# A change to a kernel

A Trainium2 kernel in Tile. Each change is traced through the code before it is run; then its result is given, and at the end why.

## The inputs

From the reference program:

~~~python
kernel_name = 'mk_decoder_postln_d4_seqx_r8_b645d0'
~~~

The reference program's inputs, by name, type and shape:

~~~text
x: float32 [4, 512, 128]
ctx_1024: float32 [4, 154, 128]
mask_BxSxS2_ik1: int32 [4, 512, 154]
mask_Bx1xSxS2_bk1: bool [4, 1, 512, 154]
L0_attn_Wq: float32 [128, 128]
L0_attn_bq: float32 [128]
L0_attn_Wk: float32 [128, 128]
L0_attn_bk: float32 [128]
L0_attn_Wv: float32 [128, 128]
L0_attn_bv: float32 [128]
L0_attn_Wo: float32 [128, 128]
L0_attn_bo: float32 [128]
L0_xattn_Wq: float32 [128, 128]
L0_xattn_bq: float32 [128]
L0_xattn_Wk: float32 [128, 128]
L0_xattn_bk: float32 [128]
L0_xattn_Wv: float32 [128, 128]
L0_xattn_bv: float32 [128]
L0_xattn_gamma: float32 [128]
L0_xattn_beta: float32 [128]
L0_ffn_w1_w: float32 [512, 128]
L0_ffn_w1_s: float32 [512]
L0_ffn_w2_w: float32 [512, 128]
L0_ffn_w2_s: float32 [512]
L0_ffn_h1_w: float32 [512, 512]
L0_ffn_h1_s: float32 [512]
L0_ffn_h2_w: float32 [512, 512]
L0_ffn_h2_s: float32 [512]
L0_ffn_w3_w: float32 [128, 512]
L0_ffn_w3_s: float32 [128]
L1_attn_W_in: float32 [128, 512]
L1_attn_conv_w: float32 [256, 4]
L1_attn_conv_b: float32 [256]
L1_attn_W_x: float32 [256, 40]
L1_attn_W_dt: float32 [8, 256]
L1_attn_b_dt: float32 [256]
L1_attn_A_log: float32 [256, 16]
L1_attn_D: float32 [256]
L1_attn_W_out: float32 [256, 128]
L1_xattn_Wq: float32 [128, 128]
L1_xattn_bq: float32 [128]
L1_xattn_Wk: float32 [128, 128]
L1_xattn_bk: float32 [128]
L1_xattn_Wv: float32 [128, 128]
L1_xattn_bv: float32 [128]
L1_xattn_Wo: float32 [128, 128]
L1_xattn_bo: float32 [128]
L1_ffn_w_q: float32 [128, 512]
L1_ffn_w_k: float32 [128, 512]
L1_ffn_w_gate: float32 [128, 64]
L1_ffn_value_experts: float32 [8, 8, 128, 64]
L1_ffn_output_experts: float32 [8, 8, 64, 128]
L2_attn_w_q: float32 [128, 1024]
L2_attn_w_kv: float32 [128, 1024]
L2_attn_w_o: float32 [1024, 128]
L2_attn_k_weights: float32 [1, 16, 1, 64]
L2_xattn_Wq: float32 [128, 128]
L2_xattn_bq: float32 [128]
L2_xattn_Wk: float32 [128, 128]
L2_xattn_bk: float32 [128]
L2_xattn_Wv: float32 [128, 128]
L2_xattn_bv: float32 [128]
L2_xattn_Wo: float32 [128, 128]
L2_xattn_bo: float32 [128]
L2_ffn_dw_kernel: float32 [128, 1, 3]
L2_ffn_dw_bias: float32 [128]
L2_ffn_pw_w: float32 [128, 128]
L2_ffn_pw_b: float32 [128]
L2_ffn_router_w: float32 [8, 128]
L2_ffn_router_b: float32 [8]
L2_ffn_expert_w: float32 [8, 128, 128]
L2_ffn_expert_b: float32 [8, 128]
L2_ffn_out_w: float32 [128, 128]
L2_ffn_out_b: float32 [128]
L2_ffn_norm_w: float32 [128]
L2_ffn_ff_down_w: float32 [32, 128]
L2_ffn_ff_down_b: float32 [32]
L2_ffn_ff_up_w: float32 [128, 32]
L2_ffn_ff_up_b: float32 [128]
L3_attn_W_down: float32 [128, 128]
L3_attn_tokeys: float32 [16, 8, 8]
L3_attn_toqueries: float32 [16, 8, 8]
L3_attn_tovalues: float32 [16, 8, 8]
L3_attn_W_unify: float32 [128, 128]
L3_attn_b_unify: float32 [128]
L3_xattn_Wq: float32 [128, 128]
L3_xattn_Wk: float32 [128, 128]
L3_xattn_Wv: float32 [128, 128]
L3_xattn_Wo: float32 [128, 128]
L3_ffn_shared_gate: float32 [128, 352]
L3_ffn_shared_up: float32 [128, 352]
L3_ffn_shared_down: float32 [352, 128]
L3_ffn_routed_gate: float32 [7, 128, 352]
L3_ffn_routed_up: float32 [7, 128, 352]
L3_ffn_routed_down: float32 [7, 352, 128]
L3_ffn_Wr: float32 [128, 7]
L3_ffn_routing_bias: float32 [7]
~~~

## The kernel

This version passes the check below. Parts that the changes do not touch are left out, as marked.

~~~python
# ... lines 1 to 5 stand in the diff
from concourse import mybir
from concourse._compat import with_exitstack
from concourse.masks import make_causal_mask, make_identity
F32 = mybir.dt.float32
BF16 = mybir.dt.bfloat16
U8 = mybir.dt.uint8
I32 = mybir.dt.int32
AF = mybir.ActivationFunctionType
ALU = mybir.AluOpType
AX = mybir.AxisListType
PE, ACT = mybir.EngineType.PE, mybir.EngineType.Activation
DVE, POOL = mybir.EngineType.DVE, mybir.EngineType.Pool
P = 128
B, S, D = 4, 512, 128
NT = S // P
H, DK = 16, 8
KC = 154
KR = KC - P
# ... lines 24 to 31 left out
def _rows(v):
    v = np.asarray(v).reshape(1, -1)
    return np.broadcast_to(v, (P, v.shape[1]))
def _cols(v):
    return np.asarray(v).reshape(-1, P).T
def _fold(w):
    w = np.asarray(w)
    return w.reshape(-1, P, w.shape[1]).transpose(1, 0, 2).reshape(P, -1)
def _tall(w):
    w = np.asarray(w)
    out = np.zeros((P, w.shape[1]), w.dtype)
    out[: w.shape[0]] = w
    return out
# ... lines 45 to 60 stand in the diff
    for h in range(H):
        out[h, :, h, :] = t[h].T
    return out.reshape(P, P)
def _rope_tables():
    freq = np.exp(np.arange(0, D, 2, dtype=np.float32) * np.float32(-np.log(10000.0) / D))
    ang = np.arange(S, dtype=np.float32)[:, None] * freq[None, :]
    return _fold(np.cos(ang).astype(np.float32)), _fold(np.sin(ang).astype(np.float32))
def _layer_params(name, p):
    if name == "L0_attn":
# ... lines 70 to 84 stand in the diff
            out |= dict(bo=_rows(p["bo"]))
        if "gamma" in p:
            out |= dict(gamma=_rows(p["gamma"]), beta=_rows(p["beta"]))
        return out
    if name == "L0_ffn":
        return dict(
            w1=p["w1_w"].T, w2=p["w2_w"].T, s1=_cols(p["w1_s"]), s2=_cols(p["w2_s"]),
            h1=_fold(p["h1_w"].T), h1s=_cols(p["h1_s"]), h2=_fold(p["h2_w"].T), h2s=_cols(p["h2_s"]),
            w3=_fold(p["w3_w"].T), s3=_rows(p["w3_s"]),
# ... lines 94 to 96 left out
        for at in (0, 64, 96):
# ... lines 98 to 108 left out
        return dict(wq=p["w_q"], wk=p["w_k"], wg=p["w_gate"], ve=ve, oe=oe)
    if name in ("L1_ffn", "L2_attn"):
        return dict(wq=p["w_q"], wkv=p["w_kv"], kw=_cols(p["k_weights"]), wo=_fold(p["w_o"]))
    if name == "L2_ffn":
        return dict(
            dwk=p["dw_kernel"].reshape(P, 3), dwb=_cols(p["dw_bias"]), pw=p["pw_w"].T, pwb=_cols(p["pw_b"]),
            rw=p["router_w"].T, rb=_rows(p["router_b"]),
            ew=p["expert_w"].transpose(2, 0, 1).reshape(P, -1), eb=_rows(p["expert_b"]),
            ow=p["out_w"].T, ob=_rows(p["out_b"]), nw=_rows(p["norm_w"]),
            dn=p["ff_down_w"].T, dnb=_tall(p["ff_down_b"].reshape(-1, 1)), up=_tall(p["ff_up_w"].T),
            upb=_rows(p["ff_up_b"]),
        )
# ... lines 121 to 127 stand in the diff
        gate = np.concatenate([p["shared_gate"][None], p["routed_gate"]]).transpose(1, 0, 2).reshape(P, -1)
        up = np.concatenate([p["shared_up"][None], p["routed_up"]]).transpose(1, 0, 2).reshape(P, -1)
        dn = np.concatenate([p["shared_down"][None], p["routed_down"]])
        full = np.zeros((8, 3 * P, P), dn.dtype)
        full[:, : dn.shape[1]] = dn
        dn = full.reshape(8, 3, P, P).transpose(2, 0, 1, 3).reshape(P, -1)
        return dict(wr=p["Wr"], rb=_rows(p["routing_bias"]), gate=gate, up=up, dn=dn)
# ... lines 135 to 142 left out
def decoder_kernel(ctx: ExitStack, tc: tile.TileContext, x, ctxT, mask1, mask3, packs, offsets, out, layers):
    nc = tc.nc
    PSUM = bass.MemoryType.PSUM
    const = ctx.enter_context(tc.tile_pool(name="const", bufs=1))
# ... lines 147 to 152 stand in the diff
            return
        if "close" in bank:
            bank.pop("close").close()
        stack = bank["close"] = ExitStack()
        bank["top"] = top
        for name in top:
            bank[name] = stack.enter_context(tc.tile_pool(name=f"ps_{name}", bufs=1, space=PSUM))
    for name, bufs in (("s", 2), ("y", 1), ("v", 1)):
        bank[name] = ctx.enter_context(tc.tile_pool(name=f"ps_{name}", bufs=bufs, space=PSUM))
    ctx.callback(lambda: bank["close"].close())
    def next_of(kind):
        names = ring[kind]
        n = turns[names] = turns.get(names, -1) + 1
        return names[n % len(names)]
    def psum2(name):
        at = next_of("s")
        return bank[at].tile([P, 2, 512], F32, tag=at, name=name)
    def psum_pair(name):
        at = next_of("p")
        if at == "yv":
# ... lines 173 to 180 stand in the diff
        return bank[at].tile([P, 512], dtype, tag=at, name=name)
    def psum_v(name, at="v"):
        return bank[at].tile([P, 512], F32, tag=at, name=name)
    xres = xpool.tile([P, B * NT, D], F32, tag="x", name="x_in")
    def load_x(b):
        nc.sync.dma_start(xres[:, b * NT : (b + 1) * NT, :], x[b].rearrange("(t p) d -> p t d", p=P))
    weights = {}
    def load_weights(i):
        name = layers[i]
# ... lines 190 to 202 stand in the diff
    mk3 = const.tile([P, B * NT, KC], U8, name="mk3")
    mk1 = const.tile([P, B * NT, KC], U8, name="mk1")
    nc.sync.dma_start(ctx_sb, ctxT.rearrange("b d k -> d b k"))
    nc.sync.dma_start(mk3, mask3.rearrange("b o (t p) k -> p (b o t) k", p=P))
    def load_mask1(side):
        with tc.tile_pool(name="mask_raw", bufs=1, side=side) as mp:
            raw = mp.tile([P, B * NT, KC], I32, name="raw")
            nc.sync.dma_start(raw, mask1.rearrange("b (t p) k -> p (b t) k", p=P))
            yield
            nc.vector.tensor_scalar(mk1, raw, 0.0, None, ALU.is_equal)
    ctx.enter_context(tc.manual_schedule(engines={PE, ACT, DVE, POOL}))
    ident = const.tile([P, P], F32, name="ident")
# ... lines 215 to 222 stand in the diff
    for e in range(8):
# ... lines 224 to 235 stand in the diff
    diagl = const.tile([P, 4], F32, name="diagl")
    nc.vector.tensor_reduce(diagl, ident.rearrange("p (g k) -> p g k", g=4)[:, :, :KR], AX.X, ALU.max)
    turn = [0]
    def evacuate(dst, src):
        turn[0] ^= 1
        if turn[0]:
            nc.scalar.copy(dst, src)
        else:
            nc.vector.tensor_copy(dst, src)
    def ln_stats(ys, n, tag):
        mv = small.tile([P, n, 2], F32, tag=f"mv{tag}", name=f"mv{tag}")
        for t in range(n):
            st = small.tile([P, 6], F32, tag="st", name="st")
# ... lines 249 to 266 left out
    def with_bias(b, rows, pool, cur, bufs=1):
        xs = cur["x"][:, b * NT : (b + 1) * NT, :]
        xb = pool.tile([P, NT, D], F32, tag="xb", name="xb", bufs=bufs)
        nc.gpsimd.tensor_tensor(xb, xs, rows[:, None, :].to_broadcast([P, NT, D]), ALU.add)
        return xb
    READY, TAIL, PIECE = "ready", "tail", "piece"
    class Room:
        def __init__(self, name, side):
            self.name, self.side, self.open = name, side, []
        def take(self, kind, bufs=2):
            stack = ExitStack()
            self.open.append(stack)
            return stack.enter_context(tc.tile_pool(name=f"{self.name}_{kind}", bufs=bufs, side=self.side))
# ... lines 280 to 308 stand in the diff
        return avs
    def divided(avs, o, j):
        pt = psum_a("pto")
        for qt in range(NT):
            nc.tensor.transpose(pt[:, qt * P : (qt + 1) * P], avs[:, qt * P : (qt + 1) * P], ident)
        ptv = pt.rearrange("p (t g k) -> p t g k", t=NT, g=4)
        rec = small.tile([P, NT, 4], F32, tag="rec", name="rec")
        nc.vector.reciprocal(rec, ptv[:, :, :, DK])
        nc.vector.tensor_tensor(
            o[:, :, 4 * j : 4 * j + 4, :], ptv[:, :, :, :DK], rec[:, :, :, None].to_broadcast([P, NT, 4, DK]), ALU.mult
        )
    def out_pieces(b, o, w, keep, cur, new, last, split=False):
# ... lines 321 to 340 left out
    def finish_pieces(b, ys, new, last, split=False):
# ... lines 342 to 354 left out
    class Agenda(dict):
# ... lines 356 to 359 left out
        def first(self, step, pieces):
            for i, f in enumerate(pieces):
                self.setdefault(step + i, []).insert(0, f)
        def run(self, step):
            for f in self.pop(step, []):
                f()
        def rest(self):
            while self:
                for f in self.pop(min(self)):
# ... lines 369 to 397 stand in the diff
            def values():
                pv = psum_a("pv")
                for kt in range(NT):
                    nc.tensor.matmul(
                        pv[:, kt * P : (kt + 1) * P], lhsT=src[:, kt * P : (kt + 1) * P], rhs=w["wv"],
                        start=True, stop=True,
                    )
                pvv = pv.rearrange("p (t h d) -> p t h d", t=NT, h=H)
                if "bv" in w:
                    bv = w["bv"].rearrange("p (h d) -> p h d", h=H)[:, None, :, :].to_broadcast([P, NT, H, DK])
                    nc.vector.tensor_tensor(m["v"][:, :, :, :DK], pvv, bv, ALU.add)
# ... lines 409 to 441 stand in the diff
            b, j = divmod(n, 4)
# ... lines 443 to 453 stand in the diff
                for r, st in enumerate(sts):
                    pT = work[0].tile([P, S], F32, tag="pT", name="pT", bufs=12)
                    nc.scalar.activation(pT, st, AF.Exp)
                    weights_of[s, 2 * gp + r] = pT
            return exps
        def sums(s, h):
            n, kt = divmod(s, NT)
            b, j = divmod(n, 4)
            m = made[b]
            if kt == 0 and h == 0:
                m["av"] = psum_v("av")
            part = slice(256 * h, 256 * h + 256)
            for g in range(4):
                nc.tensor.matmul(
                    m["av"][32 * g : 32 * g + 32, part], lhsT=m["v"][:, kt, 4 * j + g, :],
                    rhs=weights_of[s, g][:, part], start=(kt == 0 and h == 0), stop=(kt == NT - 1),
                    skip_group_check=True,
# ... lines 471 to 473 left out
            for g in range(4):
                weights_of.pop((s, g))
            if kt == NT - 1:
                avs = copied(m["av"], keep)
                at = s + LAG + 1
# ... lines 479 to 485 stand in the diff
        def step(s):
            a, v = s + LEAD, s - LAG
            for h in range(2):
                red = first(a, h) if a < steps else None
                exps = second(s, 1 - h) if 0 <= s < steps else None
                if red:
                    red()
                if exps:
# ... lines 494 to 508 stand in the diff
        for s in range(-LEAD, 0):
            step(s)
            yield PIECE
            for f in agenda.pop(s, []):
                f()
                yield PIECE
# ... lines 515 to 521 stand in the diff
            agenda.run(s)
            yield PIECE
        room.leave(2)
        yield TAIL
        yield from agenda.rest()
# ... lines 527 to 547 left out
    def l3_attn(w, cur, new, last, room):
        keep, pool = room.take("keep"), room.take("early")
        def source(b):
            xd = pool.tile([P, S], F32, tag="xd", name="xd", bufs=1)
            def down():
                pd = psum_a("xd")
                nc.tensor.matmul(pd, lhsT=w["wd"], rhs=cur["xT"][:, b, :], start=True, stop=True)
                evacuate(xd, pd)
            return xd, [down]
        yield from self_attention(w, source, DK ** -0.25, DK ** -0.25, room, keep, pool, cur, new, last)
# ... lines 558 to 572 stand in the diff
        def masks(b):
            bt = slice(b * NT, (b + 1) * NT)
            mq = pool.tile([P, NT, KC], BF16, tag="mq", name="mq")
            nc.vector.tensor_scalar(mq, mask[:, bt, :], 0.0, MASKED, ALU.not_equal, ALU.mult)
# ... lines 577 to 580 left out
            def turn_over(dst, of):
# ... lines 582 to 584 left out
                evacuate(dst, pt)
            def leftover():
                nc.gpsimd.memset(ml, 0.0)
                nc.gpsimd.tensor_copy(ml[:, :, :, :KR], mq[:, :, None, P:].to_broadcast([P, NT, 4, KR]))
            return [
                lambda: (turn_over(mT, lambda t: mq[:, t, :P]), leftover()),
                lambda: turn_over(mlT, lambda t: ml[:, t].rearrange("p g k -> p (g k)")),
            ]
        def prepare(b):
# ... lines 594 to 622 stand in the diff
                nc.tensor.matmul(pv[:, :P], lhsT=cb[:, :P], rhs=w["wv"], start=True, stop=True)
                for g in range(4):
                    nc.tensor.matmul(
                        pv[32 * g : 32 * g + KR, P : 2 * P], lhsT=cb[:, P:KC], rhs=w["wv"], start=True, stop=True,
                        skip_group_check=True,
                    )
                pm = pv[:, :P].rearrange("p (h d) -> p h d", d=DK)
                if "bv" in w:
                    nc.vector.tensor_tensor(m["v"][:, 0, :, :DK], pm, w["bv"].rearrange("p (h d) -> p h d", d=DK), ALU.add)
                else:
                    nc.vector.tensor_copy(m["v"][:, 0, :, :DK], pm)
                for g in range(4):
                    rows = slice(32 * g, 32 * g + KR)
                    of = pv[rows, P : 2 * P].rearrange("p (j g d) -> p j g d", g=4, d=DK)[:, :, g, :]
                    to = m["v2"][rows, :, g, :DK]
                    if "bv" in w:
                        bv = w["bv"][rows, :].rearrange("p (j g d) -> p j g d", g=4, d=DK)[:, :, g, :]
                        nc.vector.tensor_tensor(to, of, bv, ALU.add)
                    else:
# ... lines 642 to 649 stand in the diff
            scs, sts = [], []
            if a is not None:
                ma, ja = made[a // 4], a % 4
                for qp in range(2):
                    sc = psum2("scx")[:, :, : 2 * KC].rearrange("p r (i k) -> p r i k", k=KC)
                    scs.append(sc)
                    if mask is not None:
                        for r in range(2):
                            nc.tensor.matmul(
                                sc[:, r], lhsT=identb, rhs=ma["mq"][:, 2 * qp : 2 * qp + 2, :], start=True,
                                stop=False, skip_group_check=True,
                            )
            if n is not None:
                mn, jn = made[n // 4], n % 4
                sts = [psum_a("stx") for r in range(2)]
                if mask is not None:
                    for st in sts:
                        nc.tensor.matmul(st, lhsT=identb, rhs=mn["mT"], start=True, stop=False, skip_group_check=True)
# ... lines 668 to 689 stand in the diff
                pT = work[0].tile([P, S], F32, tag="pTx", name="pTx", bufs=8)
                nc.scalar.activation(pT, st, AF.Exp)
                weights_of[n, 2 * (1 - gp) + r] = pT
        def left(n):
            b, j = divmod(n, 4)
            m = made[b]
# ... lines 696 to 705 stand in the diff
        def sums(n):
            b, j = divmod(n, 4)
            av = made[b]["av"] = psum_v("avx")
            for g in range(4):
                nc.tensor.matmul(
                    av[32 * g : 32 * g + 32, :], lhsT=made[b]["v"][:, 0, 4 * j + g, :], rhs=weights_of.pop((n, g)),
                    start=True, stop=False, skip_group_check=True,
                )
        def more_sums(n):
# ... lines 715 to 735 left out
            if j == 3:
# ... lines 737 to 743 left out
                def outer():
                    applied(ys, zt, NT, *stats)
                    nc.gpsimd.tensor_tensor(ys, ys, w["gamma"][:, None, :].to_broadcast([P, NT, D]), ALU.mult)
                    nc.gpsimd.tensor_tensor(ys, ys, w["beta"][:, None, :].to_broadcast([P, NT, D]), ALU.add)
                    nc.gpsimd.tensor_tensor(ys, ys, xs, ALU.add)
                agenda.add(n + 2, [inner, outer] + finish_pieces(b, ys, new, last, split=True))
        def step(n):
            a = n + 2 if n + 2 < units else None
            now = n if 0 <= n < units else None
            half(a, now, 0)
# ... lines 754 to 760 stand in the diff
                yield PIECE
            half(a, now, 1)
            if 0 <= n - 1 < units:
# ... lines 764 to 769 stand in the diff
        yield PIECE
        for n in range(-2, 0):
            yield from step(n)
        yield READY
        work.append(room.take("work"))
        for n in range(units + 1):
            if n % 4 == 0 and n // 4 + 1 < B:
                (agenda.first if n else agenda.add)(n, prepare(n // 4 + 1))
            yield from step(n)
# ... lines 779 to 785 left out
        return cross_attention(w, cur, new, last, room, 1.0, shuffled=True)
# ... lines 787 to 801 left out
    class Causal:
# ... lines 803 to 805 left out
        def __init__(self, pool, room):
            self.ap, self.room, self.work = pool, room, None
            self.mask = pool.tile([P, P], BF16, name="cmaskb", bufs=1)
            make_causal_mask(nc, self.mask, MASKED)
            self.nm = {}
            self.pr = {}
            self.pT = {}
        def scores(self, u, part, q, k):
            sc = psum2("scc")
            for i, (qt, at) in enumerate(self.PARTS[part]):
                n = (qt + 1) * P
                for r in range(2):
                    rows = slice(64 * r, 64 * r + 64)
                    nc.tensor.matmul(
                        sc[:, r, at : at + n], lhsT=q[rows, qt * P : n], rhs=k[rows, :n], start=(i == 0), stop=False,
                        skip_group_check=True,
                    )
            for qt, at in self.PARTS[part]:
                for r in range(2):
                    nc.tensor.matmul(
                        sc[:, r, at + qt * P : at + (qt + 1) * P], lhsT=identb, rhs=self.mask, start=False, stop=True,
                        skip_group_check=True,
                    )
            nt = len(self.PARTS[part])
            nm = small.tile([P, 2, 2], F32, tag=f"nm{part}", name="nm")
# ... lines 831 to 833 left out
            def maxima():
                for i, (qt, at) in enumerate(self.PARTS[part]):
                    nc.vector.tensor_reduce(nm[:, i, :], sc[:, :, at : at + (qt + 1) * P], AX.X, ALU.max, negate=True)
            def exps():
                for i, (qt, at) in enumerate(self.PARTS[part]):
                    to = at + (qt + 1) * P
# ... lines 840 to 852 left out
        def turned(self, u, part):
            pt = psum2("ptc")
            for p in range(3):
                for kt, at in self.KEYS[part]:
                    for r in range(2):
                        for qt, of in sorted(self.PARTS[p]):
                            if qt >= kt:
                                to, lo = at + (qt - kt) * P, of + kt * P
# ... lines 861 to 867 left out
        def products(self, u, part, av, v, end=False):
            for kt, at in self.KEYS[part]:
                n = S - kt * P
                for r in range(2):
                    nc.tensor.matmul(
                        av[64 * r : 64 * r + 64, kt * P :], lhsT=v[:, kt, 64 * r : 64 * r + 64],
                        rhs=self.pT[u, part][:, r, at : at + n], start=(kt == 0), stop=end,
                        skip_group_check=True,
                    )
    def l1_ffn(w, cur, new, last, room):
        NH, NE, DH, NC = 8, 8, 64, 4
# ... lines 879 to 881 left out
        made, gates, yTs, oTs, gTs, waiting = {}, {}, {}, {}, {}, []
# ... lines 883 to 894 left out
        def gate(b):
            src = state_T[:, b, :]
# ... lines 897 to 913 left out
            def split():
                rest = gm.rearrange("p (t c r) e -> p t c (r e)", t=NT, c=NC)
                left = pool.tile([P, NT, NC, 2 * NE], F32, tag="left", name="left", bufs=1)
                for i in range(3):
                    part = pb[:, :, :, i, :]
# ... lines 919 to 932 left out
        def queries_keys(u):
            b, c = divmod(u, NC)
            src, cols = state_T[:, b, :], slice(c * P, (c + 1) * P)
# ... lines 936 to 944 left out
        def values(u, t):
            b, c = divmod(u, NC)
            src = state_T[:, b, :]
            ps = psum2("psve")
            for r in range(2):
                h = 2 * c + r
                nc.tensor.matmul(
                    ps[:, r, :], lhsT=src[:, t * P : (t + 1) * P], rhs=w["ve"][:, h * 512 : (h + 1) * 512],
                    start=True, stop=True,
                )
            tmp = pool.tile([P, 2, NE, DH], F32, tag="vtmp", name="vtmp")
            nc.vector.tensor_tensor(
                tmp, ps.rearrange("p r (e k) -> p r e k", e=NE),
                gates[b][0][:, t, 2 * c : 2 * c + 2, :, None].to_broadcast([P, 2, NE, DH]), ALU.mult,
            )
            of = nc.gpsimd if u else nc.vector
            of.tensor_tensor(tmp[:, :, :4], tmp[:, :, :4], tmp[:, :, 4:], ALU.add)
            of.tensor_tensor(tmp[:, :, :2], tmp[:, :, :2], tmp[:, :, 2:4], ALU.add)
            of.tensor_tensor(
                made[u][2][:, t, :].rearrange("p (r k) -> p r k", r=2), tmp[:, :, 0], tmp[:, :, 1], ALU.add
            )
        def gated(u, ee):
            b, c = divmod(u, NC)
            rows = slice(64 * (c % 2), 64 * (c % 2) + 64)
# ... lines 969 to 978 left out
        def project_next():
            if waiting and (len(waiting) > 1 or waiting[0] == (units - 1, 3)):
                project(*waiting.pop(0))
# ... lines 982 to 1103 left out
    def l2_attn(w, cur, new, last, room):
# ... lines 1105 to 1111 left out
        made, ypo, oTs = {}, {}, {}
        agenda = Agenda()
        state_x, state_T = cur["x"], cur["xT"]
        def queries_keys(u):
            b, c = divmod(u, NC)
            src, cols = state_T[:, b, :], slice(c * P, (c + 1) * P)
# ... lines 1118 to 1125 left out
        def values(u):
            b, c = divmod(u, NC)
            src, cols = state_T[:, b, :], slice(c * P, (c + 1) * P)
            ps = psum_t("psv")
            for t in range(NT):
                nc.tensor.matmul(
                    ps[:, t * P : (t + 1) * P], lhsT=src[:, t * P : (t + 1) * P], rhs=w["wkv"][:, cols],
                    start=True, stop=True,
                )
            v = pool.tile([P, NT, P], F32, tag="v", name="v", bufs=3)
            made[u].append(v)
            nc.vector.tensor_copy(v, ps.rearrange("p (t d) -> p t d", t=NT))
# ... lines 1138 to 1247 left out
        def hidden(b, of, to, wt, ws, tag, oo, rs=(0, 1), later=None):
# ... lines 1249 to 1290 left out
        mask = load_mask1("right" if room.side == "left" else "left")
# ... lines 1292 to 1333 left out
    def l2_ffn(w, cur, new, last, room):
        NE, HID = 8, 32
        steps = B * NT
        keep, pool = room.take("keep"), room.take("early")
        made, agenda, state_T = {}, Agenda(), cur["xT"]
# ... lines 1339 to 1431 left out
        def ends(b):
# ... lines 1433 to 1445 left out
            def scaled():
                for t in range(NT):
                    nc.vector.scalar_tensor_tensor(
                        hn[:, t, :], hp[:, t, :], ms[:, t : t + 1], w["nw"], ALU.mult, ALU.mult
                    )
                nc.gpsimd.tensor_tensor(xb, xb, hn, ALU.add)
# ... lines 1452 to 1486 left out
    def l3_ffn(w, cur, new, last, room):
        NE, HID, NCH = 8, 352, 3
# ... lines 1489 to 1493 left out
        def routed(b):
            src = xT[:, b, :]
# ... lines 1496 to 1523 left out
        def gated(b, e, c):
            src = xT[:, b, :]
# ... lines 1526 to 1567 left out
        steps = B * NE * NCH
# ... lines 1569 to 1588 left out
    def l1_attn(w, cur, new, last, room):
        NS, R, NQ = 16, 8, 2
        steps = NS // NQ
# ... lines 1592 to 1608 left out
        made = {}
        early, late = Agenda(), Agenda()
        def prepare(b):
            src = state_T[:, b, :]
# ... lines 1613 to 1643 left out
            def exponentials(c):
# ... lines 1645 to 1649 left out
                bias = w["bdt"][:, c : c + 1]
# ... lines 1651 to 1715 left out
        def summed(g, c):
# ... lines 1717 to 1720 left out
            for i in range(NQ):
                n = j * NQ + i
                nc.tensor.matmul(
                    m["acc"][c], lhsT=ident, rhs=m["h", j][c][:, i, :], start=(n == 0), stop=(n == NS - 1),
                    skip_group_check=True,
                )
        def outputs(b):
# ... lines 1728 to 1736 left out
            def projected():
                yp = psum_a("yps")
                yps.append(yp)
                for t in range(NT):
                    for c in range(2):
                        nc.tensor.matmul(
                            yp[:, t * P : (t + 1) * P], lhsT=yt[:, c, t * P : (t + 1) * P], rhs=wout[:, c, :],
                            start=(c == 0), stop=(c == 1),
                        )
# ... lines 1746 to 1773 left out
        for g in range(total + 1):
# ... lines 1775 to 1793 left out
            if j == 0 and b >= 1:
                late.run(g)
                pieces = outputs(b - 1)
# ... lines 1797 to 1815 left out
        dict(s=("s",), t=SINGLE, a=SINGLE), dict(s=("s",), t=SINGLE + ("y",), a=SINGLE + ("y",)),
        dict(t=SINGLE, a=SINGLE),
    ]
    FORWARD = [
        dict(p=("s",), t=SINGLE, a=SINGLE), dict(p=("s", "s", "yv"), t=SINGLE, a=SINGLE), dict(p=("s",), t=SINGLE, a=SINGLE),
# ... lines 1821 to 1833 left out
    class Layer:
        def __init__(self, i, cur):
            name = layers[i]
            self.new, self.rings = {}, RINGS.get(name, ATTENTION)
            side = "left" if i % 2 == 0 else "right"
            self.gen = run[name](weights[name], cur, self.new, i == len(layers) - 1, Room(f"l{i}", side))
        def go(self, phase):
            ring.clear()
            ring.update(self.rings[phase])
            return next(self.gen, TAIL) == PIECE
# ... lines 1844 to 1851 left out
    if "L0_ffn" not in layers:
        for _ in load_mask1("left"):
            pass
    if layers[0] in THIRD:
        banks(("s3",))
    layer = Layer(0, cur)
    while layer.go(0):
        pass
    for i, name in enumerate(layers):
# ... lines 1861 to 1867 stand in the diff
        if not last:
# ... lines 1869 to 1876 stand in the diff
            banks(SINGLE)
        after = None if last else Layer(i + 1, layer.new)
        ended, begun = False, last
        pattern = "" if last else ORDER.get(layers[i + 1], "")
        for who in chain(pattern, cycle("ABB")):
            if ended and begun:
                break
            if who == "A":
                ended = ended or not layer.go(2)
# ... lines 1886 to 1890 left out
        layer = after
def kernel(**inputs):
# ... lines 1893 to 1900 left out
    offsets = {}
# ... lines 1902 to 1904 left out
        at, offsets[name] = 0, {}
# ... lines 1906 to 1921 left out
~~~

## The check

Each version is built for the chip and then run in the instruction-level simulator with its race detector on. The run must end, and the outputs must be finite and agree with the reference within bounds. A version can fail by a data race, a semaphore race, a deadlock, NaN or inf, wrong values, a read of memory that it has not written, or a refusal by the build. The simulator fills memory that was never written with NaN and refuses most reads of bytes that still belong to an earlier tile. Tile gives a tile its slot at its first write; tiles of one tag take their slots in the order in which the code first writes them, while other ready work may be reordered; a deadlock over slots is found when the kernel is built.

## Change 1, to the kernel above

~~~diff
--- before.py
+++ after.py
@@ -1,5 +1,5 @@
 from contextlib import ExitStack
-from itertools import chain, cycle
+from itertools import chain, count, cycle
 import numpy as np
 import concourse.bass as bass
 import concourse.tile as tile
@@ -45,16 +45,9 @@
 def _heads(w):
     w = np.asarray(w)
     n = w.shape[0]
-    return w.reshape(n, 4, 4, DK).transpose(0, 2, 1, 3).reshape(n, P)
-def _slot(j):
-    return DK * ((j + 1) % 4)
-def _head_bias(b, extra=0.0):
-    v = np.asarray(b).reshape(4, 4, DK)
-    out = np.zeros((4, 4, 32), np.float32)
-    for j in range(4):
-        out[j, :, DK * j : DK * j + DK] = v[j]
-        out[j, :, _slot(j)] = extra
-    return out.reshape(4, P).T
+    return w.reshape(n, 8, 2, DK).transpose(0, 2, 3, 1).reshape(n, P)
+def _head_bias(b):
+    return _heads(np.asarray(b).reshape(1, -1)).T
 def _block_diag(t):
     t = np.asarray(t)
     out = np.zeros((H, DK, H, DK), t.dtype)
@@ -70,15 +63,13 @@
         cos, sin = _rope_tables()
         return dict(
             cos=cos, sin=sin,
-            wq=_heads(p["Wq"].T), wk=_heads(p["Wk"].T), bq=_head_bias(p["bq"]), bk=_head_bias(p["bk"], 1.0),
+            wq=_heads(p["Wq"].T), wk=_heads(p["Wk"].T), bq=_head_bias(p["bq"]), bk=_head_bias(p["bk"]),
             wv=p["Wv"].T, bv=_rows(p["bv"]), wo=p["Wo"].T, bo=_rows(p["bo"]),
         )
     if name.endswith("xattn"):
         out = dict(wq=_heads(p["Wq"].T), wk=_heads(p["Wk"].T), wv=p["Wv"].T)
         if "bq" in p:
-            out |= dict(bq=_head_bias(p["bq"]), bk=_head_bias(p["bk"], 1.0), bv=_rows(p["bv"]))
-        else:
-            out |= dict(bk=_head_bias(np.zeros(P, np.float32), 1.0))
+            out |= dict(bq=_head_bias(p["bq"]), bk=_head_bias(p["bk"]), bv=_rows(p["bv"]))
         if "Wo" in p:
             out |= dict(wo=p["Wo"].T)
         if "bo" in p:
@@ -121,7 +112,6 @@
     if name == "L3_attn":
         return dict(
             wd=p["W_down"], wq=_heads(_block_diag(p["toqueries"])), wk=_heads(_block_diag(p["tokeys"])),
-            bk=_head_bias(np.zeros(P, np.float32), 1.0),
             wv=_block_diag(p["tovalues"]), wo=p["W_unify"], bo=_rows(p["b_unify"]),
         )
     if name == "L3_ffn":
@@ -147,6 +137,7 @@
     wpool = ctx.enter_context(tc.tile_pool(name="wpool", bufs=2))
     xpool = ctx.enter_context(tc.tile_pool(name="xpool", bufs=2))
     small = ctx.enter_context(tc.tile_pool(name="small", bufs=6))
+    dram = ctx.enter_context(tc.tile_pool(name="dram", bufs=2, space=bass.MemoryType.DRAM))
     bank, ring, turns = {}, {}, {}
     def banks(top):
         if bank.get("top") == top:
@@ -173,8 +164,8 @@
             return [bank[k].tile([P, 512], F32, tag=k, name=name + k) for k in "yv"]
         t = bank[at].tile([P, 2, 512], F32, tag=at, name=name)
         return [t[:, 0, :], t[:, 1, :]]
-    def psum_t(name, shape=(P, 512), dtype=F32):
-        at = next_of("t")
+    def psum_t(name, shape=(P, 512), dtype=F32, kind="t"):
+        at = next_of(kind)
         return bank[at].tile(list(shape), dtype, tag=at, name=name)
     def psum_a(name, dtype=F32):
         at = next_of("a")
@@ -190,13 +181,15 @@
         n = packs[name].shape[1]
         large = name.endswith("ffn")
         w = wpool.tile([P, WMAX[large]], F32, tag=f"w{large}", name=f"w_{name}", bufs=1 if large else 2)
+        weights[name] = {k: w[:, a : a + m] for k, (a, m) in offsets[name].items()}
+        weights[name]["spare"] = w[:, n:]
         for at in range(0, n, 2048):
             to = min(n, at + 2048)
             nc.sync.dma_start(w[:, at:to], packs[name][:, at:to])
-        weights[name] = {k: w[:, a : a + m] for k, (a, m) in offsets[name].items()}
-        weights[name]["spare"] = w[:, n:]
+            yield
     load_x(0)
-    load_weights(0)
+    for _ in load_weights(0):
+        pass
     for b in range(1, B):
         load_x(b)
     ctx_sb = const.tile([P, B, KC], F32, name="ctx_sb")
@@ -215,8 +208,6 @@
     make_identity(nc, ident)
     mhalf = const.tile([P, 4], F32, name="mhalf")
     nc.vector.memset(mhalf, -0.5)
-    nothing = const.tile([P, 4], F32, name="nothing")
-    nc.vector.memset(nothing, 0.0)
     eps5 = const.tile([P, 4], F32, name="eps5")
     nc.vector.memset(eps5, 1.0e-5)
     order = const.tile([P, 8], F32, name="order")
@@ -224,12 +215,8 @@
         nc.vector.memset(order[:, e : e + 1], float(8 - e))
     identb = const.tile([P, P], BF16, name="identb")
     nc.vector.tensor_copy(identb, ident)
-    diag = const.tile([P, 4], F32, name="diag")
-    nc.vector.tensor_reduce(diag, ident.rearrange("p (g k) -> p g k", g=4), AX.X, ALU.max)
-    some = const.tile([P, 4, 4], F32, name="some")
-    nc.vector.tensor_reduce(some, ident.rearrange("p (g j k) -> p j g k", g=4, j=4), AX.X, ALU.max)
-    member = const.tile([P, 4], F32, name="member")
-    nc.vector.tensor_reduce(member, some, AX.X, ALU.max)
+    halves = const.tile([P, 2], BF16, name="halves")
+    nc.vector.tensor_reduce(halves, ident.rearrange("p (r k) -> p r k", r=2), AX.X, ALU.max)
     shifts = const.tile([P, len(LOG1P_T)], F32, name="shifts")
     for i, (_, shift, _) in enumerate(LOG1P_T):
         nc.vector.memset(shifts[:, i : i + 1], shift)
@@ -280,29 +267,76 @@
         def leave(self, n=None):
             for _ in range(len(self.open) if n is None else n):
                 self.open.pop().close()
-    ALL_ROWS = 32
-    def projected(w, rhs, n, pool, name):
-        pj = psum_a("ps_proj")
-        nc.tensor.matmul(pj[:, :n], lhsT=w, rhs=rhs, start=True, stop=True)
-        raw = pool.tile([P, n], F32, tag=name, name=name, bufs=1)
-        nc.scalar.copy(raw, pj[:, :n])
-        return raw
-    def copy_of(dst, raw, scales, bias, j):
-        bias = nothing if bias is None else bias
-        nc.gpsimd.tensor_scalar(
-            dst[:, j, :], raw, scales[:, j : j + 1], bias[:, j : j + 1], ALU.mult, ALU.add
-        )
     def scaled(what, scale, pool, name):
         if scale == 1.0:
             return what
-        t = pool.tile([P, 4], F32, name=name, bufs=1)
+        t = pool.tile([P, 1], F32, name=name, bufs=1)
         nc.vector.tensor_scalar(t, what, scale, None, ALU.mult)
         return t
-    def link_maxima(nm, qT, j):
-        pm = psum_a("pmx")
-        for qt in range(NT):
-            nc.tensor.transpose(pm[:, qt * P : (qt + 1) * P], nm[:, qt].rearrange("p g k -> p (g k)"), ident)
-        nc.vector.tensor_tensor(qT[:, j, :], qT[:, j, :], pm, ALU.add)
+    Q_PART, K_PART, AT = (0, 0, 1, 1, 0, 2), (0, 1, 0, 1, 2, 0), (0, 8, 16, 24, 48, 56)
+    SLOT = 32
+    class Operands:
+        def __init__(self, pool, keys):
+            self.pool, self.keys = pool, keys
+            self.q = [pool.tile([P, 8, S], BF16, name=f"qP{i}", bufs=1) for i in range(2)]
+            self.k = [pool.tile([P, 8, keys], BF16, name=f"kP{i}", bufs=1) for i in range(2)]
+            self.nm = [pool.tile([P, 4 * NT, 64], BF16, name=f"nmP{i}", bufs=1) for i in range(2)]
+            self.top = {}
+        def clear(self, i):
+            for t in (self.q[i], self.k[i]):
+                for at in (SLOT, 64 + SLOT):
+                    nc.gpsimd.memset(t[at : at + 16, :, :], 0.0)
+            for at in (SLOT, 64 + SLOT):
+                nc.gpsimd.memset(self.k[i][at : at + 3, :, :], 1.0)
+            if i == 0:
+                for t in self.nm:
+                    nc.gpsimd.memset(t, 0.0)
+        def again(self, i):
+            for at in (SLOT, 64 + SLOT):
+                nc.gpsimd.memset(self.q[i][at : at + 3, :, :], 0.0)
+        def fill(self, dst, order, w, rhs, n, scale, bias, name):
+            pj = psum_a("ps_proj")
+            nc.tensor.matmul(pj[:, :n], lhsT=w, rhs=rhs, start=True, stop=True)
+            raw = self.pool.tile([P, n], F32, tag=f"raw{name}", name="raw", bufs=1)
+            if bias is None:
+                nc.scalar.activation(raw, pj[:, :n], AF.Copy, scale=scale)
+            else:
+                nc.scalar.activation(raw, pj[:, :n], AF.Identity, bias=bias, scale=scale)
+            part = self.pool.tile([P, 3, n], BF16, tag=f"part{name}", name="part", bufs=1)
+            nc.gpsimd.tensor_copy(part[:, 0, :], raw)
+            nc.gpsimd.tensor_tensor(raw, raw, part[:, 0, :], ALU.subtract)
+            nc.gpsimd.tensor_copy(part[:, 1, :], raw)
+            nc.gpsimd.tensor_tensor(part[:, 2, :], raw, part[:, 1, :], ALU.subtract)
+            far = dram.tile([3, P, n], BF16, tag=f"far{name}{n}", name="far")
+            for i in range(3):
+                nc.sync.dma_start(far[i], part[:, i, :])
+            for i in range(3):
+                for of, at in zip(order, AT):
+                    for r in range(2):
+                        if of == i:
+                            nc.sync.dma_start(
+                                dst[64 * r + at : 64 * r + at + DK, :, :],
+                                far[i, 64 * r : 64 * r + 64, :].rearrange("(k p) c -> k p c", k=DK),
+                            )
+        def maxima(self, n):
+            if n not in self.top:
+                self.top[n] = small.tile([P, NT, 4], F32, tag="top", name="top")
+            return self.top[n]
+        def split_maxima(self, n):
+            top = self.top.pop(n).rearrange("p t g -> p (t g)")
+            to = [self.nm[n % 2][:, :, SLOT + i] for i in range(3)]
+            nc.gpsimd.tensor_copy(to[0], top)
+            nc.gpsimd.tensor_tensor(top, top, to[0], ALU.subtract)
+            nc.gpsimd.tensor_copy(to[1], top)
+            nc.gpsimd.tensor_tensor(to[2], top, to[1], ALU.subtract)
+        def link_maxima(self, n):
+            pm = psum_t("pmx", (P, 2, S), BF16, "a")
+            nm = self.nm[n % 2].rearrange("p (t g) k -> p t (g k)", t=NT)
+            for i in range(2):
+                for qt in range(NT):
+                    nc.tensor.transpose(pm[:, i, qt * P : (qt + 1) * P], nm[:, qt, i * P : (i + 1) * P], identb)
+            q = self.q[n // 4 % 2][:, 2 * (n % 4) : 2 * (n % 4) + 2, :]
+            nc.vector.tensor_tensor(q, q, pm, ALU.add)
     def copied(av, keep):
         avs = keep.tile([P, S], F32, tag="avs", name="avs", bufs=1)
         nc.scalar.copy(avs, av)
@@ -369,29 +403,25 @@
                     f()
                     yield PIECE
     def head_buffers(pool, tiles):
-        nmbuf, vbuf = [pool.tile([P, NT, 4, 32], F32, name=f"nmbuf{i}", bufs=1) for i in range(4)], []
+        vbuf = []
         for i in range(2):
             vbuf.append(pool.tile([P, tiles, H, 32], F32, name=f"vbuf{i}", bufs=1))
-        def clear(j):
-            nc.gpsimd.memset(nmbuf[j], 0.0)
         def fill(i):
             nc.gpsimd.memset(vbuf[i], 0.0)
             nc.gpsimd.memset(vbuf[i][:, :, :, DK : DK + 1], 1.0)
-        return nmbuf, vbuf, clear, fill
+        return vbuf, fill
     def self_attention(w, source, q_scale, k_scale, room, keep, pool, cur, new, last):
-        LEAD, LAG = 5, 2
+        LEAD, LAG = 6, 2
         bqs = scaled(w["bq"], q_scale, pool, "bqs") if "bq" in w else None
-        q_scales = scaled(member, q_scale, pool, "q_scales")
-        k_scales = scaled(member, k_scale, pool, "k_scales")
-        nmbuf, vbuf, clear, fill = head_buffers(pool, NT)
-        clear(0)
+        ops = Operands(pool, S)
+        vbuf, fill = head_buffers(pool, NT)
+        ops.clear(0)
         made = {}
         agenda = Agenda()
         def prepare(b):
             src, pieces = source(b)
             m = made[b] = {
-                "qT": pool.tile([P, 4, S], F32, tag="qT", name="qT"),
-                "kT": pool.tile([P, 4, S], F32, tag="kT", name="kT"),
+                "q": ops.q[b % 2], "k": ops.k[b % 2],
                 "v": vbuf[b % 2],
                 "o": keep.tile([P, NT, H, DK], F32, tag="o", name="o", bufs=1),
             }
@@ -409,33 +439,29 @@
                 else:
                     nc.vector.tensor_copy(m["v"][:, :, :, :DK], pvv)
             def queries():
-                m["q"] = projected(w["wq"], src, S, pool, "q_raw")
-                copy_of(m["qT"], m["q"], q_scales, bqs, 0)
+                if b == 1:
+                    ops.clear(1)
+                elif b:
+                    ops.again(b % 2)
+                ops.fill(m["q"], Q_PART, w["wq"], src, S, q_scale, bqs, "")
             def keys():
-                m["k"] = projected(w["wk"], src, S, pool, "k_raw")
-                copy_of(m["kT"], m["k"], k_scales, w["bk"], 0)
-            def copies(j):
-                if b == 0:
-                    clear(j)
-                copy_of(m["qT"], m["q"], q_scales, bqs, j)
-                copy_of(m["kT"], m["k"], k_scales, w["bk"], j)
+                ops.fill(m["k"], K_PART, w["wk"], src, S, k_scale, w.get("bk"), "")
             t = 16 * b
-            at = [(t - 12, pieces[:-1]), (t - 10, pieces[-1:]), (t - 8, [queries, keys]), (t - 2, [values])]
-            return at + [(t - 8 + 4 * j, [lambda j=j: copies(j)]) for j in range(1, 4)]
+            return [
+                (t - 16, pieces[:-1]), (t - 14, pieces[-1:]), (t - 13, [queries]), (t - 11, [keys]), (t - 3, [values])
+            ]
         def first(a, gp):
             n, qt = divmod(a, NT)
             b, j = divmod(n, 4)
-            m, nm = made[b], nmbuf[j]
+            m, top = made[b], ops.maxima(n)
             sc = psum2("sc")
             for r in range(2):
-                at = 32 * (2 * gp + r)
+                rows = slice(64 * r, 64 * r + 64)
                 nc.tensor.matmul(
-                    sc[:, r, :], lhsT=m["qT"][at : at + ALL_ROWS, j, qt * P : (qt + 1) * P],
-                    rhs=m["kT"][at : at + ALL_ROWS, j, :], start=True, stop=True,
-                )
-            return lambda: nc.vector.tensor_reduce(
-                nm[:, qt, 2 * gp : 2 * gp + 2, _slot(j)], sc, AX.X, ALU.max, negate=True
-            )
+                    sc[:, r, :], lhsT=m["q"][rows, 2 * j + gp, qt * P : (qt + 1) * P],
+                    rhs=m["k"][rows, 2 * j + gp, :], start=True, stop=True,
+                )
+            return lambda: nc.vector.tensor_reduce(top[:, qt, 2 * gp : 2 * gp + 2], sc, AX.X, ALU.max, negate=True)
         weights_of, work = {}, []
         def second(s, gp):
             n, kt = divmod(s, NT)
@@ -443,11 +469,11 @@
             m = made[b]
             sts = []
             for r in range(2):
-                at = 32 * (2 * gp + r)
+                rows = slice(64 * r, 64 * r + 64)
                 st = psum_a("st")
                 nc.tensor.matmul(
-                    st, lhsT=m["kT"][at : at + ALL_ROWS, j, kt * P : (kt + 1) * P],
-                    rhs=m["qT"][at : at + ALL_ROWS, j, :], start=True, stop=True,
+                    st, lhsT=m["k"][rows, 2 * j + gp, kt * P : (kt + 1) * P], rhs=m["q"][rows, 2 * j + gp, :],
+                    start=True, stop=True,
                 )
                 sts.append(st)
             def exps():
@@ -479,7 +505,7 @@
                 agenda.add(at, [lambda: divided(avs, m["o"], j)])
                 if j == 3:
                     pieces = out_pieces(b, m["o"], w, keep, cur, new, last, split=True)
-                    gaps = (1, 4, 5, 6, 9) if b < B - 1 else range(1, 6)
+                    gaps = (2, 5, 6, 7, 10) if b < B - 1 else range(1, 6)
                     for gap, f in zip(gaps, pieces, strict=True):
                         agenda.add(at + gap, [f])
         steps = 16 * B
@@ -494,15 +520,15 @@
                     exps()
                 if 0 <= v < steps:
                     sums(v, h)
-                if h == 0:
-                    if a >= NT and a % NT == 0 and a <= steps:
-                        n = a // NT - 1
-                        link_maxima(nmbuf[n % 4], made[n // 4]["qT"], n % 4)
+                if h == 0 and a % NT == 1 and NT < a <= steps + 1:
+                    ops.link_maxima(a // NT - 1)
+            if a % NT == NT - 1 and 0 <= a < steps:
+                ops.split_maxima(a // NT)
         for at, fs in prepare(0):
             agenda.add(at, fs)
         agenda.add(-LEAD, [lambda: fill(0)])
         agenda.add(0, [lambda: fill(1)])
-        for s in range(-12, -LEAD):
+        for s in range(-16, -LEAD):
             for f in agenda.pop(s, []):
                 f()
                 yield PIECE
@@ -515,7 +541,7 @@
         yield READY
         work.append(room.take("work"))
         for s in range(steps + LAG):
-            if s % 16 == 4 and s // 16 + 1 < B:
+            if s % 16 == 0 and s // 16 + 1 < B:
                 for at, fs in prepare(s // 16 + 1):
                     agenda.add(at, fs)
             step(s)
@@ -558,15 +584,15 @@
     def cross_attention(w, cur, new, last, room, scale, mask=None, shuffled=False):
         keep, pool = room.take("keep"), room.take("early")
         bqs = scaled(w["bq"], scale, pool, "bqs") if "bq" in w else None
-        q_scales = scaled(member, scale, pool, "q_scales")
-        nmbuf, vbuf, clear, fill_values = head_buffers(pool, 1)
-        kls = [pool.tile([P, 4, 4, 32], F32, name=f"kl{i}", bufs=1) for i in range(2)]
+        ops = Operands(pool, KC)
+        vbuf, fill_values = head_buffers(pool, 1)
+        kls = [pool.tile([P, 8, 2, 32], BF16, name=f"kl{i}", bufs=1) for i in range(2)]
         v2s = [pool.tile([P, 4, 4, 32], F32, name=f"v2{i}", bufs=1) for i in range(2)]
         def fill(i):
             fill_values(i)
             nc.gpsimd.memset(v2s[i], 0.0)
             nc.gpsimd.tensor_copy(v2s[i][:, :, :, DK], diagl[:, None, :].to_broadcast([P, 4, 4]))
-        clear(0)
+        ops.clear(0)
         made = {}
         agenda = Agenda()
         units = 4 * B
@@ -594,29 +620,28 @@
             src = cur["xT"][:, b, :]
             cb = ctx_sb[:, b, :]
             m = made[b] = {
-                "qT": pool.tile([P, 4, S], F32, tag="qT", name="qT"),
-                "kT": pool.tile([P, 4, KC], F32, tag="kT", name="kT"),
+                "q": ops.q[b % 2], "k": ops.k[b % 2],
                 "kl": kls[b % 2], "v": vbuf[b % 2], "v2": v2s[b % 2],
             }
             if shuffled:
                 m["zt"] = keep.tile([P, NT, D], F32, tag="zt", name="zt")
             else:
                 m["o"] = keep.tile([P, NT, H, DK], F32, tag="o", name="o")
-            def heads(j):
-                if j == 0:
-                    m["k"] = projected(w["wk"], cb, KC, pool, "k_raw")
-                    m["q"] = projected(w["wq"], src, S, pool, "q_raw")
-                copy_of(m["kT"], m["k"], member, w["bk"], j)
-                copy_of(m["qT"], m["q"], q_scales, bqs, j)
-                if b < 2 and j == 0:
+            def queries():
+                if b == 1:
+                    ops.clear(1)
+                ops.fill(m["q"], Q_PART, w["wq"], src, S, scale, bqs, "q")
+                if b > 1:
+                    ops.again(b % 2)
+            def keys():
+                ops.fill(m["k"], K_PART, w["wk"], cb, KC, 1.0, w.get("bk"), "k")
+                if b < 2:
                     nc.gpsimd.memset(m["kl"], 0.0)
-                if b == 0 and j > 0:
-                    clear(j)
-                if b < 2 and j == 1:
                     fill(b)
+            def last_keys():
                 nc.gpsimd.tensor_tensor(
-                    m["kl"][:, j, :, :KR], m["kT"][:, j, None, P:].to_broadcast([P, 4, KR]),
-                    diag[:, :, None].to_broadcast([P, 4, KR]), ALU.mult,
+                    m["kl"][:, :, :, :KR], m["k"][:, :, None, P:].to_broadcast([P, 8, 2, KR]),
+                    halves[:, None, :, None].to_broadcast([P, 8, 2, KR]), ALU.mult,
                 )
             def values():
                 pv = psum_a("pvx")
@@ -642,8 +667,7 @@
                         nc.vector.tensor_copy(to, of)
             more = masks(b) if mask is not None else [lambda: None] * 2
             return [
-                lambda: heads(0), lambda: (heads(1), more[0]()), lambda: (heads(2), more[1](), values()),
-                lambda: heads(3),
+                lambda: (queries(), keys()), lambda: (more[0](), last_keys()), lambda: (more[1](), values()),
             ]
         weights_of, work = {}, []
         def half(a, n, gp):
@@ -668,22 +692,22 @@
             for qt in range(NT):
                 for r in range(2):
                     if a is not None:
-                        rows = slice(32 * (2 * gp + r), 32 * (2 * gp + r) + ALL_ROWS)
+                        rows = slice(64 * r, 64 * r + 64)
                         nc.tensor.matmul(
-                            scs[qt // 2][:, r, qt % 2, :], lhsT=ma["qT"][rows, ja, qt * P : (qt + 1) * P],
-                            rhs=ma["kT"][rows, ja, :], start=(mask is None), stop=True, skip_group_check=True,
+                            scs[qt // 2][:, r, qt % 2, :], lhsT=ma["q"][rows, 2 * ja + gp, qt * P : (qt + 1) * P],
+                            rhs=ma["k"][rows, 2 * ja + gp, :], start=(mask is None), stop=True,
+                            skip_group_check=True,
                         )
                 for r in range(2):
                     if n is not None and qt == 0:
-                        g = 2 * (1 - gp) + r
-                        rows = slice(32 * g, 32 * g + ALL_ROWS)
+                        rows, p = slice(64 * r, 64 * r + 64), 2 * jn + 1 - gp
                         nc.tensor.matmul(
-                            sts[r], lhsT=mn["kT"][rows, jn, :P], rhs=mn["qT"][rows, jn, :],
+                            sts[r], lhsT=mn["k"][rows, p, :P], rhs=mn["q"][rows, p, :],
                             start=(mask is None), stop=True, skip_group_check=True,
                         )
             for qp, sc in enumerate(scs):
                 nc.vector.tensor_reduce(
-                    nmbuf[ja][:, 2 * qp : 2 * qp + 2, 2 * gp : 2 * gp + 2, _slot(ja)].rearrange("p i r -> p r i"),
+                    ops.maxima(a)[:, 2 * qp : 2 * qp + 2, 2 * gp : 2 * gp + 2].rearrange("p i r -> p r i"),
                     sc, AX.X, ALU.max, negate=True,
                 )
             for r, st in enumerate(sts):
@@ -696,10 +720,11 @@
             sl = psum_a("sl")
             if mask is not None:
                 nc.tensor.matmul(sl, lhsT=identb, rhs=m["mlT"], start=True, stop=False, skip_group_check=True)
-            nc.tensor.matmul(
-                sl, lhsT=m["kl"][:, j].rearrange("p g k -> p (g k)"), rhs=m["qT"][:, j, :],
-                start=(mask is None), stop=True, skip_group_check=True,
-            )
+            for gp in range(2):
+                nc.tensor.matmul(
+                    sl[64 * gp : 64 * gp + 64, :], lhsT=m["kl"][:, 2 * j + gp].rearrange("p r k -> p (r k)"),
+                    rhs=m["q"][:, 2 * j + gp, :], start=(mask is None), stop=True, skip_group_check=True,
+                )
             pL = work[0].tile([P, S], F32, tag="pL", name="pL", bufs=2)
             nc.scalar.activation(pL, sl, AF.Exp)
             weights_of[n, 4] = pL
@@ -754,7 +779,7 @@
             if 0 <= n - 1 < units:
                 sums(n - 1)
             if 0 <= n + 1 < units:
-                link_maxima(nmbuf[(n + 1) % 4], made[(n + 1) // 4]["qT"], (n + 1) % 4)
+                ops.link_maxima(n + 1)
             yield PIECE
             for f in agenda.pop(n, []):
                 f()
@@ -764,6 +789,8 @@
                 more_sums(n - 1)
             if now is not None:
                 left(n)
+            if a is not None:
+                ops.split_maxima(a)
             yield PIECE
         agenda.add(-3, prepare(0))
         agenda.run(-3)
@@ -1861,7 +1888,8 @@
         last = i == len(layers) - 1
         cur["aside"] = []
         if not last:
-            load_weights(i + 1)
+            loads = load_weights(i + 1)
+            next(loads)
             if layers[i + 1] == "L2_ffn":
                 cur["aside"] += split_bias(weights[layers[i + 1]])
         layer.new["x"] = xpool.tile([P, B * NT, D], F32, tag="x", name=f"x{i}")
@@ -1869,8 +1897,14 @@
             layer.new["xT"] = xpool.tile([P, B, S], F32, tag="xT", name=f"xT{i}")
         if name in THIRD:
             banks(("s3",))
-        while layer.go(1):
-            pass
+        for n in count(1):
+            if not layer.go(1):
+                break
+            if n % 3 == 0 and not last:
+                next(loads, None)
+        if not last:
+            for _ in loads:
+                pass
         for f in cur["aside"]:
             f()
         if not last and layers[i + 1] not in THIRD:
~~~

### Trace

1. The hunks, in order.
- Import of `count`.
- `_heads` becomes `reshape(n, 8, 2, DK).transpose(0, 2, 3, 1)`; `_slot` goes; `_head_bias` becomes one column [128, 1].
- Two parameter hunks drop the 1.0 rows that `bk` carried.
- New DRAM pool `dram`, bufs=2.
- `psum_t` gains `kind`.
- `load_weights` becomes a generator, one 2048-column DMA per `yield`.
- Constants `nothing`, `diag`, `some`, `member` go; `halves` [P, 2] BF16 is written by a `tensor_reduce` with max.
- Class `Operands`: bf16 `q` [P, 8, 512], `k` [P, 8, keys], `nm` [P, 16, 64], two of each; `clear`, `again`, `fill` (tags raw, part, far), `split_maxima`, `link_maxima` (bf16 PSUM `pm` [P, 2, 512], ring "a").
- `head_buffers` loses `nmbuf`; LEAD 5 to 6; new agenda steps.
- `first`, `second`, `half` contract over 64 rows, index `2 * j + gp`.
- `gaps`, the link and split conditions, prologue from -16, `prepare` at `s % 16 == 0`.
- Cross attention: `kls` bf16 [P, 8, 2, 32], `queries`, `keys`, `last_keys`; `left` in two matmuls of 64 output partitions.
- Main loop spreads the weight loads.

2. Layout. A projection row is `r*64 + d*8 + p` for head `2p + r`. `far[i, 64r:64r+64]` viewed `(k p) c -> k p c` with k=8 sends row `d*8+p` to `dst[64r+at+d, p]`. With `p = 2j+gp` the head is `4j + 2gp + r`, which matches `v[:, kt, 4*j+g]` with `g = 2*gp + r`. The parts pair as (0,0), (0,1), (1,0), (1,1), (0,2), (2,0): a three-term bf16 split missing only terms near 2^-24. Heads and values agree.

3. Are all 64 contracted rows written? `AT` covers 0–31 and 48–63 of each half, and `clear` sets rows 32–47 and 96–111 to 0, then k rows 32–34 and 96–98 to 1. The memsets start at partitions 32 and 96. `raw` and `part` cover all 128 partitions. Every row has a writer before `first(0, ·)`, since `ops.clear(0)` and the fills at -13 and -11 precede step -6; `clear(1)` runs in `queries` for b=1.

4. The maxima. `top[:, qt, 2gp:2gp+2]` is filled for qt 0..3, gp 0..1 before `a % NT == 3` calls `split_maxima`. `nm` viewed `p t (g k)` has 256 columns; block i holds g = 2i, 2i+1, so `pm[:, i]` has head r at partitions 64r+32..34, which lands on `q[:, 2j+i]`. All other columns of `nm` are zero from `clear(0)`, both buffers, so data rows receive +0 in fp32 and round back to the same bf16. The score becomes s minus max.

5. Timing in self attention, a = s+6. n=0: split at a=3 (s=-3), link at a=5 (s=-1), `second` from s=0. n=7: split s=25, link s=27, used from s=28. n=15: split a=63, link a=65 ≤ 65 (s=59), used from 60. `nm[n%2]` is rewritten at a=4n+11, after its link at 4n+5. Each link precedes its use.

6. Reuse of `q[b%2]`, `k[b%2]`. For b=2, `queries` is at step 19 and `keys` at 21; batch 0 was last read by `second(15)`. First reader is `first(32)` at s=26. `again` zeroes rows 32–34 before it. `prepare(1)` at s=0 adds `pieces[:-1]` at step 0, popped by `agenda.run(0)` after `step(0)`. `values` at t-3 = 29 rewrites `vbuf[0]`, last read by `sums(15)` at s=17. In self attention `raw` and `part` share tags for q and k with bufs=1, `raw` freed after its last GpSimd read and `part` after its DMAs. No overlap arises.

7. Cross attention order. For n=4, `prepare(2)` puts `(queries, keys)` at step 4, run after `half(6, 4, 0)`. `q[0]` was last read by `left(3)` in step 3. First read of batch 2's `q[0]` is a=8 at step 6. `last_keys` at step 5 rewrites `kls[0]`, last read in `left(3)`; `values` at step 6 follows `sums(3)` at step 4 and `more_sums(3)`. For n=0, `agenda.add(0, prepare(1))` gives steps 0, 1, 2 if `add` spreads as `first` does; its lines are left out. `half(4, 2, 0)` at step 2 then finds q and k filled. Split of a ends step a-2, link comes in step a-1, use in step a. The order holds.

8. `left`. `kl[:, p, r', :26]` keeps only rows of half r', so output partition `64gp + 32r' + key` is head `g = 2gp + r'`, the old layout. Columns 26–31 are zero from the memset. With a mask, the `start=True` matmul sets bits on all four quadrants and both halves add; without one, each `start=True` clears only its own two quadrants, as the Trainium skill, "PSUM — Partial Sum Buffer", states of the zero region. Both cases are right.

9. PSUM banks. `sc[:, r]` and `sts[r]` put the two row tiles in different banks. `pm` is 2×512×2 = 2048 bytes, one bank. The same PSUM page says a 2-byte transpose writes aligned pairs and overwrites; runs of 128 at even offsets satisfy that. `tensor_tensor(q, q, pm)` has one PSUM input. Ring kind "a" is a key of every printed attention ring.

10. DMA through DRAM. `far` is a pool tile, so its writes and reads are tracked; all DMAs are bf16 to bf16 from `nc.sync`, no cast. The SBUF side steps partitions in dim 0 only, starting at 0, 8, …, 120. For keys, rows are 154×2 = 308 bytes, contiguous. The DMAs write partitions disjoint from the memsets.

11. Build legality. `halves` is a bf16 output of a max over 0/1 values; the Trainium skill does not say whether the builder's low-precision check covers max, so this stays open. `AF.Copy` has an immediate scale and no bias; `Identity` takes a [P, 1] bias. GpSimd operands are all in SBUF. The GpSimd reads and writes of `fill` and `split_maxima` stay on the same partitions.

12. Space per partition, self attention. Old: qT and kT 2×2×8 KiB = 32, raws 4, nmbuf 8, total 44 KiB. New: q, k 32, nm 4, raw 2, part 3, total 41 KiB. Cross: old about 16 + 4.8 + 2.6 + 8 + 4 = 35.4; new 16 + 4.8 + 4 + 2.6 + 3.9 + 2 = 33.3 KiB. Both shrink.

13. Weight loads. `weights[name]` is set before the first `yield`, so `split_bias` finds it; `Layer(i+1)` runs after `for _ in loads`. Whether `split_bias` itself emits reads at once is in lines left out. The first DMA of each pack is issued where it was before, so slot waits on `wTrue` fall at the same point. New here: an attention layer's `far` DMAs now share the SP queue with them. A large pack's slot is freed by the previous ffn layer, whose tail was traced earlier and needs no later DMA, so no cycle forms. An ffn layer's successor takes a `wFalse` slot freed two layers back.

14. Weighing. No certain fault shows in the printed lines. The riskiest new access is the refill of `q[b%2]` through `far` with `again`; it is closed by `(t - 13, [queries])` following `second(15)` and by the link condition `a % NT == 1`. The open risks are a refusal over the bf16 reduce into `halves` and the unseen `split_bias`. A pass is the likelier outcome, with a build refusal next.

Verdict before the run: it passes the check (chance of passing: 57 in 100).

### Result

The version passed the check.

## Why change 1 passed

A near version produced NaN or inf:

~~~text
NonfiniteError: pmx_414 has 124928 nan elements, 95.3125%
~~~

From that version to this one:

~~~diff
--- before.py
+++ after.py
@@ -289,5 +289,7 @@
             for at in (SLOT, 64 + SLOT):
                 nc.gpsimd.memset(self.k[i][at : at + 3, :, :], 1.0)
-            nc.gpsimd.memset(self.nm[i], 0.0)
+            if i == 0:
+                for t in self.nm:
+                    nc.gpsimd.memset(t, 0.0)
         def again(self, i):
             for at in (SLOT, 64 + SLOT):
~~~

The fragile place is the pair of `nm` buffers. They alternate by unit (`self.nm[n % 2]`), while `clear(i)` is called by batch: `ops.clear(0)` at the start, `ops.clear(1)` only in `queries` for b=1. `split_maxima` writes 3 of every 64 columns, yet `link_maxima` transposes all 64 and adds them into `q`. So the other 61 columns must be zero in both buffers before unit 1 is linked. `if i == 0: for t in self.nm: nc.gpsimd.memset(t, 0.0)` ensures that.

The near version zeroed only `self.nm[i]`. In self attention, unit 1 is linked at s=3 (a=9), while `queries` for b=1 runs at agenda step 16-13=3, after `step(3)`. `nm[1]` was then still unwritten outside `SLOT..SLOT+2`. The message matches: `pmx` holds 128×2×512 = 131072 elements, and 61/64 of them is 124928, 95.3125%. It is likely the first link of unit 1; the message does not name the layer. In cross attention the link of unit 1 at step 0 also precedes `prepare(1)`'s pieces.

The rule comes from the code and the check's NaN fill of unwritten memory. On a chip, leftover SBUF bytes would be added into the query rows (not run).

The trace in hindsight. Step 4 decided it: "All other columns of `nm` are zero from `clear(0)`, both buffers". It did not note that `clear(1)` would come too late for unit 1, which is why that line matters. Recounted, the link and split steps of step 5 and the sums of step 12 (44 to 41, 35.4 to 33.3 KiB) hold. The pass settles the doubts over the bf16 max into `halves` (step 11) and `split_bias` (step 13) for the build and the simulator. Step 7 rested on the unprinted `add` and `more_sums`, step 13 on unprinted `split_bias` and layer tails.

To carry over. When a double buffer is indexed by one counter (unit) but cleared under another (batch), work out the step of the first full-width read of each copy and check that a memset of that copy comes before it. Partly written tiles that are transposed whole, and whose result is then added whole, need every column initialised.
